# First version of the DLRM tower: one-hot row picks for eight resident tables, indirect gathers for the rest, pairwise products and a three-layer MLP, on hand-synchronised engine streams

A Trainium2 kernel in raw Bass, reviewed for correctness before it was run.

## The reference

~~~python
import numpy as np
import jax
import jax.numpy as jnp
def _softmax(x, axis=-1):
    return jax.nn.softmax(x, axis=axis)
def _gelu(x):
    return jax.nn.gelu(x, approximate=True)
def _silu(x):
    return jax.nn.silu(x)
def _sigmoid(x):
    return jax.nn.sigmoid(x)
def _layernorm(x, axis=-1, eps=1e-05):
    m = jnp.mean(x, axis=axis, keepdims=True)
    v = jnp.var(x, axis=axis, keepdims=True)
    return (x - m) / jnp.sqrt(v + eps)
def _scatter_add(tgt, idx, src, axis=0):
    return tgt.at[idx].add(src)
def _segment_sum(src, seg, n):
    return jax.ops.segment_sum(src, seg, n)
kernel_name = 'mk_dlrm_tower_d1_rec_r8_82cdd1'
def setup_inputs(seed: int=0):
    np.random.seed(seed)
    _w = jnp.asarray
    def _rec_inputs():
        import jax
        import jax.numpy as jnp
        _tk = jax.random.key(seed)
        ids = jnp.stack([jax.random.randint(jax.random.fold_in(_tk, 200 + f), (2048,), 0, v, jnp.int32) for f, v in enumerate([1250, 1250, 1250, 12500, 1250, 12500, 1000, 125000, 12500, 12500, 12500, 1000, 1000, 1250, 1000, 1000, 12500, 1000, 12500, 12500, 1250, 1000, 1250, 1250, 1000, 1000])], axis=1)
        tbl_0 = 0.05 * jax.random.normal(jax.random.fold_in(_tk, 500 + 0), (1250, 128), jnp.float32)
        tbl_1 = 0.05 * jax.random.normal(jax.random.fold_in(_tk, 500 + 1), (1250, 128), jnp.float32)
        tbl_2 = 0.05 * jax.random.normal(jax.random.fold_in(_tk, 500 + 2), (1250, 128), jnp.float32)
        tbl_3 = 0.05 * jax.random.normal(jax.random.fold_in(_tk, 500 + 3), (12500, 128), jnp.float32)
        tbl_4 = 0.05 * jax.random.normal(jax.random.fold_in(_tk, 500 + 4), (1250, 128), jnp.float32)
        tbl_5 = 0.05 * jax.random.normal(jax.random.fold_in(_tk, 500 + 5), (12500, 128), jnp.float32)
        tbl_6 = 0.05 * jax.random.normal(jax.random.fold_in(_tk, 500 + 6), (1000, 128), jnp.float32)
        tbl_7 = 0.05 * jax.random.normal(jax.random.fold_in(_tk, 500 + 7), (125000, 128), jnp.float32)
        tbl_8 = 0.05 * jax.random.normal(jax.random.fold_in(_tk, 500 + 8), (12500, 128), jnp.float32)
        tbl_9 = 0.05 * jax.random.normal(jax.random.fold_in(_tk, 500 + 9), (12500, 128), jnp.float32)
        tbl_10 = 0.05 * jax.random.normal(jax.random.fold_in(_tk, 500 + 10), (12500, 128), jnp.float32)
        tbl_11 = 0.05 * jax.random.normal(jax.random.fold_in(_tk, 500 + 11), (1000, 128), jnp.float32)
        tbl_12 = 0.05 * jax.random.normal(jax.random.fold_in(_tk, 500 + 12), (1000, 128), jnp.float32)
        tbl_13 = 0.05 * jax.random.normal(jax.random.fold_in(_tk, 500 + 13), (1250, 128), jnp.float32)
        tbl_14 = 0.05 * jax.random.normal(jax.random.fold_in(_tk, 500 + 14), (1000, 128), jnp.float32)
        tbl_15 = 0.05 * jax.random.normal(jax.random.fold_in(_tk, 500 + 15), (1000, 128), jnp.float32)
        tbl_16 = 0.05 * jax.random.normal(jax.random.fold_in(_tk, 500 + 16), (12500, 128), jnp.float32)
        tbl_17 = 0.05 * jax.random.normal(jax.random.fold_in(_tk, 500 + 17), (1000, 128), jnp.float32)
        tbl_18 = 0.05 * jax.random.normal(jax.random.fold_in(_tk, 500 + 18), (12500, 128), jnp.float32)
        tbl_19 = 0.05 * jax.random.normal(jax.random.fold_in(_tk, 500 + 19), (12500, 128), jnp.float32)
        tbl_20 = 0.05 * jax.random.normal(jax.random.fold_in(_tk, 500 + 20), (1250, 128), jnp.float32)
        tbl_21 = 0.05 * jax.random.normal(jax.random.fold_in(_tk, 500 + 21), (1000, 128), jnp.float32)
        tbl_22 = 0.05 * jax.random.normal(jax.random.fold_in(_tk, 500 + 22), (1250, 128), jnp.float32)
        tbl_23 = 0.05 * jax.random.normal(jax.random.fold_in(_tk, 500 + 23), (1250, 128), jnp.float32)
        tbl_24 = 0.05 * jax.random.normal(jax.random.fold_in(_tk, 500 + 24), (1000, 128), jnp.float32)
        tbl_25 = 0.05 * jax.random.normal(jax.random.fold_in(_tk, 500 + 25), (1000, 128), jnp.float32)
        _rk = jax.random.fold_in(_tk, 7)
        r_dense_x = -0.000514642 + 1.00011 * jax.random.normal(jax.random.fold_in(_rk, 101), (2048, 128), jnp.float32)
        W_top1 = 0.0456912 * jax.random.normal(jax.random.fold_in(_tk, 801), (479, 512), jnp.float32)
        W_top2 = 0.0441942 * jax.random.normal(jax.random.fold_in(_tk, 802), (512, 256), jnp.float32)
        W_top3 = 0.0625 * jax.random.normal(jax.random.fold_in(_tk, 803), (256, 1), jnp.float32)
        b_top1 = jnp.zeros((512,), jnp.float32)
        b_top2 = jnp.zeros((256,), jnp.float32)
        return (r_dense_x, ids, tbl_0, tbl_1, tbl_2, tbl_3, tbl_4, tbl_5, tbl_6, tbl_7, tbl_8, tbl_9, tbl_10, tbl_11, tbl_12, tbl_13, tbl_14, tbl_15, tbl_16, tbl_17, tbl_18, tbl_19, tbl_20, tbl_21, tbl_22, tbl_23, tbl_24, tbl_25, W_top1, b_top1, W_top2, b_top2, W_top3)
    r_dense_x, ids, tbl_0, tbl_1, tbl_2, tbl_3, tbl_4, tbl_5, tbl_6, tbl_7, tbl_8, tbl_9, tbl_10, tbl_11, tbl_12, tbl_13, tbl_14, tbl_15, tbl_16, tbl_17, tbl_18, tbl_19, tbl_20, tbl_21, tbl_22, tbl_23, tbl_24, tbl_25, W_top1, b_top1, W_top2, b_top2, W_top3 = _rec_inputs()
    def _L0_rec_setup():
        import jax, jax.numpy as jnp
        import numpy as np
        F = 26
        D = 128
        B = 2048
        _TRIU_I, _TRIU_J = np.triu_indices(F + 1, k=1)
        _TRIU_I = jnp.asarray(_TRIU_I)
        _TRIU_J = jnp.asarray(_TRIU_J)
        key = jax.random.key(seed)
        k1, k2 = jax.random.split(key)
        sparse_x = jax.random.normal(k1, (B, F, D), dtype=jnp.float32)
        dense_x = jax.random.normal(k2, (B, D), dtype=jnp.float32)
        return {'sparse_x': sparse_x, 'dense_x': dense_x}
    _L0_rec_all = _L0_rec_setup()
    _L0_rec_in = {k: v for k, v in _L0_rec_all.items() if k in ()}
    del _L0_rec_all
    return {'r_dense_x': r_dense_x, 'ids': ids, 'tbl_0': tbl_0, 'tbl_1': tbl_1, 'tbl_2': tbl_2, 'tbl_3': tbl_3, 'tbl_4': tbl_4, 'tbl_5': tbl_5, 'tbl_6': tbl_6, 'tbl_7': tbl_7, 'tbl_8': tbl_8, 'tbl_9': tbl_9, 'tbl_10': tbl_10, 'tbl_11': tbl_11, 'tbl_12': tbl_12, 'tbl_13': tbl_13, 'tbl_14': tbl_14, 'tbl_15': tbl_15, 'tbl_16': tbl_16, 'tbl_17': tbl_17, 'tbl_18': tbl_18, 'tbl_19': tbl_19, 'tbl_20': tbl_20, 'tbl_21': tbl_21, 'tbl_22': tbl_22, 'tbl_23': tbl_23, 'tbl_24': tbl_24, 'tbl_25': tbl_25, 'W_top1': W_top1, 'b_top1': b_top1, 'W_top2': W_top2, 'b_top2': b_top2, 'W_top3': W_top3}
def reference(r_dense_x, ids, tbl_0, tbl_1, tbl_2, tbl_3, tbl_4, tbl_5, tbl_6, tbl_7, tbl_8, tbl_9, tbl_10, tbl_11, tbl_12, tbl_13, tbl_14, tbl_15, tbl_16, tbl_17, tbl_18, tbl_19, tbl_20, tbl_21, tbl_22, tbl_23, tbl_24, tbl_25, W_top1, b_top1, W_top2, b_top2, W_top3):
    import jax
    import jax.numpy as jnp
    def _L0_rec_ref(sparse_x, dense_x):
        import jax, jax.numpy as jnp
        import numpy as np
        F = 26
        D = 128
        B = 2048
        _TRIU_I, _TRIU_J = np.triu_indices(F + 1, k=1)
        _TRIU_I = jnp.asarray(_TRIU_I)
        _TRIU_J = jnp.asarray(_TRIU_J)
        combined = jnp.concatenate([sparse_x, dense_x[:, None, :]], axis=1)
        interact = jnp.einsum('bfd,bgd->bfg', combined, combined)
        return interact[:, _TRIU_I, _TRIU_J]
    e = jnp.stack([tbl_0[ids[:, 0]], tbl_1[ids[:, 1]], tbl_2[ids[:, 2]], tbl_3[ids[:, 3]], tbl_4[ids[:, 4]], tbl_5[ids[:, 5]], tbl_6[ids[:, 6]], tbl_7[ids[:, 7]], tbl_8[ids[:, 8]], tbl_9[ids[:, 9]], tbl_10[ids[:, 10]], tbl_11[ids[:, 11]], tbl_12[ids[:, 12]], tbl_13[ids[:, 13]], tbl_14[ids[:, 14]], tbl_15[ids[:, 15]], tbl_16[ids[:, 16]], tbl_17[ids[:, 17]], tbl_18[ids[:, 18]], tbl_19[ids[:, 19]], tbl_20[ids[:, 20]], tbl_21[ids[:, 21]], tbl_22[ids[:, 22]], tbl_23[ids[:, 23]], tbl_24[ids[:, 24]], tbl_25[ids[:, 25]]], axis=1)
    z = _L0_rec_ref(e, r_dense_x)
    z = z.reshape(z.shape[0], -1)
    h = jnp.concatenate([z, r_dense_x], axis=1)
    h = jnp.maximum(h @ W_top1 + b_top1, 0.0)
    h = jnp.maximum(h @ W_top2 + b_top2, 0.0)
    y = h @ W_top3
    return y
_drawn_inputs = setup_inputs
def setup_inputs(seed=0):
    import zlib
    import numpy as np
    out = dict(_drawn_inputs(seed))
    spreads = {'b_top1': (0.0, 0.1), 'b_top2': (0.0, 0.1)}
    factors = {}
    for name, (base, spread) in spreads.items():
        noise = np.random.default_rng([zlib.crc32(name.encode()), seed]).standard_normal(out[name].shape)
        drawn = base * np.exp(spread * noise) if base else spread * noise
        out[name] = jnp.asarray(drawn.astype(out[name].dtype))
    for name, factor in factors.items():
        out[name] = (out[name] * factor).astype(out[name].dtype)
    return out
~~~

## The kernel

A first version; none has passed the check yet.

The kernel computes the whole recommendation tower in eight blocks of 256 samples. Eight 1000-row tables stay in SBUF as high and low `f32r` halves, and their rows are picked by one-hot matmuls; the other 18 features come by indirect DMA and PE transposes. Pairwise products of four samples at a time go through a DRAM scratch that lays the 351 pairs out on partitions. The MLP of block `b - 1` runs beside block `b`, and counting semaphores per ring let every engine run ahead safely.

~~~python
from contextlib import ExitStack
import concourse.bass as bass
import numpy as np
from concourse import mybir
B, D, F = 2048, 128, 27
SIZES = [1250, 1250, 1250, 12500, 1250, 12500, 1000, 125000, 12500, 12500, 12500, 1000, 1000,
         1250, 1000, 1000, 12500, 1000, 12500, 12500, 1250, 1000, 1250, 1250, 1000, 1000]
P = 128
NB, TL, Q, G = 8, 2, 4, 32
C = B // NB
ROWS, CH = 125, 8
NT = 8
RESIDENT = [f for f in range(26) if SIZES[f] == ROWS * CH][:NT]
GATHERED = [f for f in range(26) if f not in RESIDENT]
NG = len(GATHERED)
ORDER = RESIDENT + GATHERED + [26]
FP = 32
H1, H2 = 512, 256
PAIRS = F * (F - 1) // 2
ZI, ZD = 9, 13
ZROWS = ZI * ZD
ZC = PAIRS // ZROWS
def pair_rows():
    flat = [28 * i + d for i in range(F - 1) for d in range(1, ZD + 1)]
    flat += [28 * i + 14 for i in range(PAIRS - len(flat))]
    return flat
def w1_order():
    def row(a, b):
        a, b = min(a, b), max(a, b)
        return a * (F - 1) - a * (a - 1) // 2 + b - a - 1
    rows = [row(ORDER[r // F], ORDER[r % F]) for r in pair_rows()]
    return np.array(rows + list(range(PAIRS, PAIRS + D)))
def build(nc, dense, ids, tables, w1, b1, w2, b2, w3, y):
    fp32, f32r, fp16, i32 = mybir.dt.float32, mybir.dt.float32r, mybir.dt.float16, mybir.dt.int32
    ALU, ACT = mybir.AluOpType, mybir.ActivationFunctionType
    scratch = nc.dram_tensor("scratch", (F * F, C), fp32, kind="Internal").ap()
    ids_v = ids.rearrange("(b q t g) f -> b t g q f", b=NB, q=Q, t=TL)
    dense_v = dense.rearrange("(b q t g) d -> b t g q d", b=NB, q=Q, t=TL)
    with ExitStack() as ctx:
        def sb(name, shape, dt=fp32):
            return ctx.enter_context(nc.sbuf_tensor(name, shape, dt))
        def ps(name, shape, dt=fp32):
            return ctx.enter_context(nc.psum_tensor(name, shape, dt))
        def sem(name):
            return ctx.enter_context(nc.semaphore(name))
        ident = sb("ident", [P, P])
        ident16 = sb("ident16", [P, P], fp16)
        rowid = sb("rowid", [P, CH])
        ids_all = sb("ids_all", [P, NB, TL, 26], i32)
        idx = sb("idx", [P, TL, 26], i32)
        ids16 = sb("ids16", [P, TL, NT], fp16)
        idb = sb("idb", [P, 2, 2, C], fp16)
        stage = sb("stage", [P, 2, CH * D])
        tab_hi = sb("tab_hi", [P, NT, CH, D], f32r)
        tab_lo = sb("tab_lo", [P, NT, CH, D], f32r)
        onehot = sb("onehot", [P, CH, C], f32r)
        rows = sb("rows", [P, TL, NG + 1, D])
        et = sb("et", [P, TL, P, FP])
        zc = sb("zc", [P, F, TL * G])
        z = sb("z", [P, ZC, C])
        dense_t = sb("dense_t", [P, C])
        w1s = sb("w1s", [P, ZC + 1, H1])
        w2s = sb("w2s", [P, H1 // P, H2])
        w3s = sb("w3s", [P, H2 // P])
        b1s = sb("b1s", [P, H1 // P])
        b2s = sb("b2s", [P, H2 // P])
        h1 = sb("h1", [P, H1 // P, C])
        h2 = sb("h2", [P, H2 // P, C])
        ys = sb("ys", [1, B])
        ring_t = [ps(f"ring_t{i}", [P, 512]) for i in range(2)]
        ring_m = [ps(f"ring_m{i}", [P, 512]) for i in range(2)]
        ring_g = [ps(f"ring_g{i}", [P, 8, P]) for i in range(2)]
        def feature(t, slot, n=1):
            return et[:, t, :, slot:slot + n].rearrange("d s f -> d f s")
        consts_ready = sem("consts_ready")
        memset_done = sem("memset_done")
        idents_ready = sem("idents_ready")
        ids_loaded = sem("ids_loaded")
        idx_loaded = [sem(f"idx_loaded{t}") for t in range(TL)]
        dense_loaded = [sem(f"dense_loaded{t}") for t in range(TL)]
        gathered = [sem(f"gathered{t}") for t in range(TL)]
        table_loaded = [sem(f"table_loaded{i}") for i in range(2)]
        weights_loaded = sem("weights_loaded")
        hi_ready = sem("hi_ready")
        lo_ready = sem("lo_ready")
        ids16_ready = sem("ids16_ready")
        onehot_ready = sem("onehot_ready")
        onehot_used = sem("onehot_used")
        t_full, t_free = sem("t_full"), sem("t_free")
        m_full, m_free = sem("m_full"), sem("m_free")
        g_full, g_act, g_dve = sem("g_full"), sem("g_act"), sem("g_dve")
        dense_t_ready = sem("dense_t_ready")
        scratch_written = sem("scratch_written")
        z_loaded = sem("z_loaded")
        y_stored = sem("y_stored")
        PAIR = NT // 2
        TU = (NG + 1 + 3) // 4
        NTU = PAIR + TL * TU
        GU = G // 8
        MU = 4
        ZDMA = 4
        def t_use(b, k):
            return b * NTU + k
        def transposed(b, t):
            return t_use(b, PAIR + (t + 1) * TU)
        def m_use(b, k):
            return k if isinstance(b, int) and b == 0 else b * (PAIR + MU) - MU + k
        def mlp_use(b, k):
            return m_use(b + 1, PAIR + k)
        def mlp_full(b, k):
            return b * MU + k + 1
        def g_use(b, t, u):
            return b * (TL * GU) + t * GU + u
        def early(n, depth):
            return isinstance(n, int) and n < depth
        block = ctx.enter_context(nc.Block())
        @block.sync
        def _(sp):
            def load_idx(b, t):
                sp.dma_start(idx[:, t, :], ids_v[b, t]).then_inc(idx_loaded[t], 16)
            def load_dense(b, t):
                sp.dma_start(rows[:, t, NG, :], dense_v[b, t]).then_inc(dense_loaded[t], 16)
            for t in range(TL):
                load_idx(0, t)
            with sp.Fori(0, NB) as b:
                for t in range(TL):
                    sp.dma_start(ids_all[:, b, t, :], ids_v[b, t]).then_inc(ids_loaded, 16)
            for t in range(TL):
                load_dense(0, t)
            for j, f in enumerate(RESIDENT):
                if j >= 2:
                    sp.wait_ge(hi_ready, j - 1)
                    sp.wait_ge(lo_ready, j - 1)
                src = tables[f].rearrange("(p c) d -> p (c d)", c=CH)
                sp.dma_start(stage[0:112, j % 2, :], src[0:112]).then_inc(table_loaded[j % 2], 16)
                sp.dma_start(stage[112:ROWS, j % 2, :], src[112:ROWS]).then_inc(table_loaded[j % 2], 16)
            sp.dma_start(w1s[0:ZROWS, 0:ZC, :], w1[0:PAIRS].rearrange("(k p) n -> p k n", p=ZROWS)).then_inc(weights_loaded, 16)
            sp.dma_start(w1s[:, ZC, :], w1[PAIRS:PAIRS + D]).then_inc(weights_loaded, 16)
            sp.dma_start(w2s[:, :, :], w2.rearrange("(k p) n -> p k n", p=P)).then_inc(weights_loaded, 16)
            sp.dma_start(w3s[:, :], w3).then_inc(weights_loaded, 16)
            sp.dma_start(b1s[:, :], b1).then_inc(weights_loaded, 16)
            sp.dma_start(b2s[:, :], b2).then_inc(weights_loaded, 16)
            def exchange(b):
                sp.wait_ge(g_act, (b + 1) * TL * GU)
                sp.wait_ge(g_dve, (b + 1) * TL * GU)
                if not early(b, 1):
                    sp.wait_ge(z_loaded, b * ZDMA * 16)
                for q in range(Q):
                    sp.dma_start(scratch.rearrange("(i j) c -> i j c", j=F)[:, :, q * TL * G:(q + 1) * TL * G],
                                 zc[32 * q:32 * q + F, :, :]).then_inc(scratch_written, 16)
                sp.wait_ge(scratch_written, (b + 1) * Q * 16)
                if not early(b, 1):
                    sp.wait_ge(m_full, mlp_full(b - 1, 1))
                base = scratch[0:1, :].offset
                for k in range(ZC):
                    n = min(ZI, F - 1 - ZI * k)
                    src = bass.AP(scratch.tensor, base + (28 * ZI * k + 1) * C, [[28 * C, n], [C, ZD], [1, C]])
                    sp.dma_start(z[0:n * ZD, k, :], src).then_inc(z_loaded, 16)
                src = bass.AP(scratch.tensor, base + 14 * C, [[28 * C, ZD], [1, C]])
                sp.dma_start(z[ZROWS - ZD:ZROWS, ZC - 1, :], src).then_inc(z_loaded, 16)
            def one_block(b):
                for t in range(TL):
                    sp.wait_ge(gathered[t], (b + 1) * NG * 16)
                    load_idx(b + 1, t)
                for t in range(TL):
                    sp.wait_ge(t_full, transposed(b, t))
                    load_dense(b + 1, t)
                exchange(b)
            one_block(0)
            with sp.Fori(1, NB - 1) as b:
                one_block(b)
            exchange(NB - 1)
            sp.wait_ge(m_free, mlp_use(NB - 1, MU - 1) + 1)
            sp.dma_start(y.rearrange("s o -> o s"), ys[:, :]).then_inc(y_stored, 16)
            sp.wait_ge(y_stored, 16)
        @block.gpsimd
        def _(pool):
            pool.memset(ident[:, :], 0.0).then_inc(memset_done, 1)
            pool.iota(rowid[:, :], pattern=[[1, CH]], base=0, channel_multiplier=CH,
                      allow_small_or_imprecise_dtypes=True).then_inc(consts_ready, 1)
            pool.wait_ge(memset_done, 1)
            pool.affine_select(out=ident[:, :], in_=ident[:, :], compare_op=ALU.not_equal, fill=1.0,
                               base=0, pattern=[[-1, P]], channel_multiplier=1).then_inc(consts_ready, 1)
            def gather(b, t):
                pool.wait_ge(idx_loaded[t], (b + 1) * 16)
                if not early(b, 1):
                    pool.wait_ge(t_full, transposed(b - 1, t))
                for k, f in enumerate(GATHERED):
                    pool.indirect_dma_start(
                        out=rows[:, t, k, :], out_offset=None, in_=tables[f],
                        in_offset=bass.IndirectOffsetOnAxis(ap=idx[:, t, NT + k:NT + k + 1], axis=0),
                    ).then_inc(gathered[t], 16)
            for t in range(TL):
                gather(0, t)
            with pool.Fori(1, NB) as b:
                for t in range(TL):
                    gather(b, t)
        @block.tensor
        def _(pe):
            def t_bank(n, k):
                if not early(n, 2):
                    pe.wait_ge(t_free, n - 1)
                return ring_t[k % 2]
            def m_bank(n, k):
                if not early(n, 2):
                    pe.wait_ge(m_free, n - 1)
                return ring_m[k % 2]
            def spread_ids(b, jj):
                bank = t_bank(t_use(b, jj), jj)
                for h in range(2):
                    for t in range(TL):
                        col = (h * TL + t) * P
                        last = nc.tensor.matmul(bank[:, col:col + P],
                                                ids16[:, t, 2 * jj + h:2 * jj + h + 1].to_broadcast([P, P]),
                                                ident16[:, :], start=True, stop=True)
                last.then_inc(t_full, 1)
            def pick_rows(b, jj):
                bank = m_bank(m_use(b, jj), jj)
                for h in range(2):
                    j = 2 * jj + h
                    if early(b, 1):
                        pe.wait_ge(hi_ready, j + 1)
                        pe.wait_ge(lo_ready, j + 1)
                    out = bank[:, h * C:(h + 1) * C]
                    for c in range(CH):
                        pe.wait_ge(onehot_ready, (b * NT + j) * CH + c + 1)
                        nc.tensor.matmul(out, tab_hi[0:ROWS, j, c, :], onehot[0:ROWS, c, :],
                                         start=(c == 0), stop=False)
                        last = nc.tensor.matmul(out, tab_lo[0:ROWS, j, c, :], onehot[0:ROWS, c, :],
                                                start=False, stop=(c == CH - 1))
                        last.then_inc(onehot_used, 1)
            def one_hots(b):
                pe.wait_ge(ids16_ready, b + 1)
                spread_ids(b, 0)
                for jj in range(PAIR):
                    if jj + 1 < PAIR:
                        spread_ids(b, jj + 1)
                    pick_rows(b, jj)
            def tile(b, t):
                pe.wait_ge(gathered[t], (b + 1) * NG * 16)
                pe.wait_ge(dense_loaded[t], (b + 1) * 16)
                for u in range(TU):
                    k = PAIR + t * TU + u
                    bank = t_bank(t_use(b, k), k)
                    for f in range(4 * u, min(4 * u + 4, NG + 1)):
                        last = nc.tensor.transpose(bank[:, (f % 4) * P:(f % 4 + 1) * P], rows[:, t, f, :], ident[:, :])
                    last.then_inc(t_full, 1)
            def products(b, t):
                pe.wait_ge(t_free, transposed(b, t))
                if t == 0:
                    pe.wait_ge(m_free, m_use(b, PAIR))
                for u in range(GU):
                    n = g_use(b, t, u)
                    if not early(n, 2):
                        pe.wait_ge(g_act, n - 1)
                        pe.wait_ge(g_dve, n - 1)
                    for k in range(8):
                        four = et[:, t, (8 * u + k) * Q:(8 * u + k + 1) * Q, :]
                        last = nc.tensor.matmul(ring_g[u % 2][:, k, 0:Q * F], four.rearrange("d s f -> d (s f)"),
                                                four[:, :, 0:F], start=True, stop=True)
                    last.then_inc(g_full, 1)
            def mlp(b):
                pe.wait_ge(z_loaded, (b + 1) * ZDMA * 16)
                pe.wait_ge(dense_t_ready, (b + 1) * TL)
                for k in range(2):
                    bank = m_bank(mlp_use(b, k), k)
                    for o in (2 * k, 2 * k + 1):
                        out, cols = bank[:, (o % 2) * C:(o % 2 + 1) * C], slice(o * P, (o + 1) * P)
                        for i in range(ZC):
                            nc.tensor.matmul(out, w1s[0:ZROWS, i, cols], z[0:ZROWS, i, :], start=(i == 0), stop=False)
                        last = nc.tensor.matmul(out, w1s[:, ZC, cols], dense_t[:, :], start=False, stop=True)
                    last.then_inc(m_full, 1)
                bank = m_bank(mlp_use(b, 2), 2)
                pe.wait_ge(m_free, mlp_use(b, 2))
                for o in range(H2 // P):
                    for i in range(H1 // P):
                        last = nc.tensor.matmul(bank[:, o * C:(o + 1) * C], w2s[:, i, o * P:(o + 1) * P], h1[:, i, :],
                                                start=(i == 0), stop=(i == H1 // P - 1))
                last.then_inc(m_full, 1)
                pe.wait_ge(m_free, mlp_use(b, 3))
                for i in range(H2 // P):
                    last = nc.tensor.matmul(ring_m[1][0:1, 0:C], w3s[:, i:i + 1], h2[:, i, :],
                                            start=(i == 0), stop=(i == H2 // P - 1))
                last.then_inc(m_full, 1)
            def tiles(b):
                tile(b, 0)
                tile(b, 1)
                products(b, 0)
                products(b, 1)
            pe.wait_ge(idents_ready, 2)
            pe.wait_ge(consts_ready, 2)
            one_hots(0)
            tiles(0)
            pe.wait_ge(weights_loaded, 6 * 16)
            with pe.Fori(1, NB) as b:
                one_hots(b)
                mlp(b - 1)
                tiles(b)
            mlp(NB - 1)
        @block.scalar
        def _(act):
            def copy_ids(b, jj):
                act.wait_ge(t_full, t_use(b, jj) + 1)
                n = b * PAIR + jj
                if not early(n, 2):
                    act.wait_ge(onehot_ready, (n - 1) * 2 * CH)
                nc.scalar.copy(idb[:, jj % 2, :, :].rearrange("p h c -> p (h c)"), ring_t[jj % 2][:, :]).then_inc(t_free, 1)
            def copy_picked(b, jj):
                act.wait_ge(onehot_used, (b * NT + 2 * jj + 2) * CH)
                src = ring_m[jj % 2][:, :].rearrange("d (h t s) -> d h t s", h=2, t=TL)
                for t in range(TL):
                    last = nc.scalar.copy(feature(t, 2 * jj, 2), src[:, :, t, :])
                last.then_inc(m_free, 1)
            def copy_transposed(b, t):
                for u in range(TU):
                    k = PAIR + t * TU + u
                    act.wait_ge(t_full, t_use(b, k) + 1)
                    nf = min(4, NG + 1 - 4 * u)
                    nc.scalar.copy(feature(t, NT + 4 * u, nf),
                                   ring_t[k % 2][:, 0:nf * P].rearrange("d (f s) -> d f s", f=nf)).then_inc(t_free, 1)
            def copy_products(b, t):
                if t == 0 and not early(b, 1):
                    act.wait_ge(scratch_written, b * Q * 16)
                for u in range(GU):
                    act.wait_ge(g_full, g_use(b, t, u) + 1)
                    for q in (0, 1):
                        last = nc.scalar.copy(
                            zc[32 * q:32 * q + F, :, t * G + 8 * u:t * G + 8 * u + 8].rearrange("i j s -> i s j"),
                            ring_g[u % 2][32 * q:32 * q + F, :, F * q:F * (q + 1)])
                    last.then_inc(g_act, 1)
            def mlp(b):
                for k in range(2):
                    act.wait_ge(m_full, mlp_full(b, k))
                    for o in (2 * k, 2 * k + 1):
                        last = nc.scalar.activation(h1[:, o, :], ring_m[k % 2][:, (o % 2) * C:(o % 2 + 1) * C], ACT.Relu,
                                                    bias=b1s[:, o:o + 1])
                    last.then_inc(m_free, 1)
                act.wait_ge(m_full, mlp_full(b, 2))
                for o in range(H2 // P):
                    last = nc.scalar.activation(h2[:, o, :], ring_m[0][:, o * C:(o + 1) * C], ACT.Relu, bias=b2s[:, o:o + 1])
                last.then_inc(m_free, 1)
                act.wait_ge(m_full, mlp_full(b, 3))
                nc.scalar.copy(ys[0:1, bass.ds(b * C, C)], ring_m[1][0:1, 0:C]).then_inc(m_free, 1)
            def one_hots(b):
                copy_ids(b, 0)
                for jj in range(PAIR):
                    if jj + 1 < PAIR:
                        copy_ids(b, jj + 1)
                    copy_picked(b, jj)
            def tiles(b):
                for t in range(TL):
                    copy_transposed(b, t)
                for t in range(TL):
                    copy_products(b, t)
            for j in range(NT):
                act.wait_ge(table_loaded[j % 2], 32 * (j // 2 + 1))
                nc.scalar.copy(tab_hi[0:ROWS, j, :, :].rearrange("p c d -> p (c d)"), stage[0:ROWS, j % 2, :]).then_inc(hi_ready, 1)
            one_hots(0)
            tiles(0)
            act.wait_ge(weights_loaded, 6 * 16)
            with act.Fori(1, NB) as b:
                one_hots(b)
                mlp(b - 1)
                tiles(b)
            mlp(NB - 1)
        @block.vector
        def _(dve):
            def cast_ids(b):
                if not early(b, 1):
                    dve.wait_ge(t_full, t_use(b - 1, PAIR))
                nc.vector.tensor_copy(ids16[:, :, :], ids_all[:, b, :, 0:NT]).then_inc(ids16_ready, 1)
            def compare(b):
                for j in range(NT):
                    if j % 2 == 0:
                        dve.wait_ge(t_free, t_use(b, j // 2) + 1)
                    for c in range(CH):
                        n = (b * NT + j) * CH + c
                        if not early(n, CH):
                            dve.wait_ge(onehot_used, n - CH + 1)
                        nc.vector.tensor_scalar(onehot[0:ROWS, c, :], idb[0:ROWS, (j // 2) % 2, j % 2, :],
                                                     rowid[0:ROWS, c:c + 1], None, ALU.is_equal).then_inc(onehot_ready, 1)
            def copy_dense(b, t):
                dve.wait_ge(t_free, transposed(b, t))
                if t == 0 and not early(b, 1):
                    dve.wait_ge(m_full, mlp_full(b - 1, 1))
                nc.vector.tensor_copy(dense_t[:, :].rearrange("d (q t g) -> d q t g", q=Q, t=TL)[:, :, t, :],
                                      et[:, t, :, F - 1].rearrange("d (g q) -> d q g", q=Q)).then_inc(dense_t_ready, 1)
            def copy_products(b, t):
                if t == 0 and not early(b, 1):
                    dve.wait_ge(scratch_written, b * Q * 16)
                for u in range(GU):
                    dve.wait_ge(g_full, g_use(b, t, u) + 1)
                    for q in (2, 3):
                        last = nc.vector.tensor_copy(
                            zc[32 * q:32 * q + F, :, t * G + 8 * u:t * G + 8 * u + 8].rearrange("i j s -> i s j"),
                            ring_g[u % 2][32 * q:32 * q + F, :, F * q:F * (q + 1)])
                    last.then_inc(g_dve, 1)
            def one_block(b):
                cast_ids(b)
                compare(b)
                for t in range(TL):
                    copy_dense(b, t)
                for t in range(TL):
                    copy_products(b, t)
            nc.vector.memset(et[:, :, :, F:FP], 0.0).then_inc(idents_ready, 1)
            dve.wait_ge(consts_ready, 2)
            nc.vector.tensor_copy(ident16[:, :], ident[:, :]).then_inc(idents_ready, 1)
            for j in range(NT):
                dve.wait_ge(hi_ready, j + 1)
                nc.vector.tensor_tensor(tab_lo[0:ROWS, j, :, :].rearrange("p c d -> p (c d)"), stage[0:ROWS, j % 2, :],
                                        tab_hi[0:ROWS, j, :, :].rearrange("p c d -> p (c d)").bitcast(fp32),
                                        ALU.subtract).then_inc(lo_ready, 1)
            dve.wait_ge(ids_loaded, NB * TL * 16)
            one_block(0)
            with dve.Fori(1, NB) as b:
                one_block(b)
def kernel(**inputs):
    import concourse.bacc as _bacc
    from concourse.bass_utils import run_bass_kernel_spmd as _run
    nc = _bacc.Bacc("TRN2", target_bir_lowering=False, num_devices=1)
    arrays, args = {}, {}
    def give(name, a):
        a = np.ascontiguousarray(a)
        arrays[f"in_{name}"] = a
        args[name] = nc.dram_tensor(f"in_{name}", a.shape, mybir.dt.from_np(a.dtype), kind="ExternalInput").ap()
        return args[name]
    tables = [give(f"tbl_{f}", inputs[f"tbl_{f}"]) for f in range(26)]
    dense = give("r_dense_x", inputs["r_dense_x"])
    ids = give("ids", np.asarray(inputs["ids"])[:, ORDER[:26]])
    w1 = give("W_top1", np.asarray(inputs["W_top1"])[w1_order()])
    w2 = give("W_top2", inputs["W_top2"])
    b1, b2, w3 = (give(n, np.asarray(inputs[n]).reshape(-1, P).T) for n in ("b_top1", "b_top2", "W_top3"))
    y = nc.dram_tensor("out_y", (B, 1), mybir.dt.float32, kind="ExternalOutput").ap()
    build(nc, dense, ids, tables, w1, b1, w2, b2, w3, y)
    r = _run(nc, [arrays], core_ids=[0])
    return r.results[0]["out_y"]
~~~

## The check

The check is the build for the chip, then a run in the instruction-level simulator with its race detector on. The run must end, and the outputs must be finite and agree with the reference within bounds. The ways it can end:

A. it passes
B. a data race: two accesses to the same memory (SBUF, PSUM or DRAM) that nothing orders, a PSUM bank conflict among them
C. a semaphore race: a wait that different increments can meet, or an increment or clear that is not ordered with a wait and can change what the wait sees
D. deadlock or hang: instructions wait on each other for ever, whether the build finds the cycle, the simulator stops, or the run times out
E. NaN or inf turns up in an output or on the way
F. wrong values: finite, but they differ from the reference by more than the check allows
G. a read of memory that was never written or still holds another tile's data, or an access out of bounds
H. the build refuses the kernel: no space, an operand or instruction that the hardware rules do not allow, or a check of the builder such as low-precision accumulation
I. the chip stops the program with an error

## The review, before the run

**Ring_m counts (least trusted).** `ring_m` is shared by row picks and the MLP. `m_bank` waits `m_free >= n - 1`, where n is the running use number.
- `PAIR = 4` and `MU = 4`. Block 0 has only picks, so they are uses 0..3.
- Trip b of `pe.Fori(1, NB)` runs `one_hots(b)` and then `mlp(b - 1)`. `m_use(b, k)` gives 8b-4+k, so trip 1 picks are 4..7 and `mlp(0)` is 8..11. Trip 7 picks are 52..55 and `mlp(6)` is 56..59. All of these match the real order.
- The trailing `mlp(NB - 1)` follows no picks, so its real uses are 60..63. `mlp_use(7, k)` is `m_use(8, PAIR + k)` = 64 - 4 + 4 + k = 64 + k. The formula counts four picks of a block 8 that does not exist.

Increments of `m_free` come only from ScalarE: 4 per block from `copy_picked` (32) and 4 per `mlp` (32), so 64 in all. When PE enters `mlp(7)`, at most 32 + 28 = 60 have happened. `m_bank(64, 0)` waits for 63. ScalarE is then at `act.wait_ge(m_full, mlp_full(7, 0))`, which needs PE's next matmul, so neither moves. Sync's wait on `m_free`, `mlp_use(NB - 1, MU - 1) + 1`, is 68, above the 64 that can ever arrive. No path closes this.

**Other counts, checked.**
- `ring_t`: `NTU` = 4 + 2·5 = 14, even, so `k % 2` agrees with the running number; `t_free >= n - 1` is right in every block.
- `ring_g`: 8 uses per block. PE waits for both `g_act` and `g_dve` at n-1.
- `onehot`: slot c is reused 8 compares later behind `onehot_used >= n - CH + 1`. `idb`: `(n - 1) * 2 * CH` covers pair n-2.
- `ids16`: rewritten after `t_use(b - 1, PAIR)`, when the previous block's spreads are done.
- `products` waits `m_use(b, PAIR)`: 4 for block 0, 8b later. Both are correct.
- `m_full`: 4 per MLP, matching `mlp_full`.

**DMA buffers.** `idx` is reloaded only after all 18 gathers (`NG * 16`), and `rows` after `transposed`. `stage` waits on both `hi_ready` and `lo_ready`. Scratch is rewritten after `z_loaded` at 64 per block, `z` after layer 1 of the previous MLP, and `zc` after `scratch_written`. Shared DMA semaphores are awaited only at full totals.

**Races.** ScalarE and VectorE read the same `ring_g` banks, but on quadrants 0-1 and 2-3. The Trainium skill's "PSUM — Partial Sum Buffer" page says different quadrants of a bank do not collide. `et` writes for block b follow PE work that follows the last reads of block b-1. The pad memset precedes everything through `idents_ready`.

**PSUM groups.** Two groups share a bank in picks and layers 1 and 2, but the first finishes before the second starts. PSUM is exactly 8 banks.

**Layout.** Slots 28i+d for d = 1..13, plus 13 at distance 14, cover all 351 pairs once. The wrapped ones have distance 28-d. `w1_order` matches the `z` rows: 117 × 3, the last chunk 104 + 13. Sample order `(q t g)` agrees between ids, scratch columns, `dense_t` and output.

**Reads and numerics.** All 27 slots and the five pads of `et` are written. `z` is read only on 0:117, tables only on 0:125. Ids below 1000 are exact in fp16, and hi plus lo restores near-fp32 rows. SBUF use is about 172 KiB per partition.

**Build doubts.** DMA pairs such as `idx[:, t, :]` against `ids_v[b, t]` ([128, 26] against [32, 4, 26]), and matmul outputs of 108 columns against a [4, 27] moving operand, rely on equal element counts being accepted. Register-valued waits and indices also need support. These could fail earlier, but look deliberate and are used consistently.

Chances: A 2%, B 4%, C 2%, D 83%, E 1%, F 1%, G 1%, H 5%, I 1%.

Forecast: D

## The result

The version deadlocked.

~~~text
DeadlockException: Deadlock detected!
simulate(): machine quiescent with 47 timeline(s) still parked — deadlock:
  core 0 I-1451: parked on DeviceAcquire { device: Engine { engine: PE, component: WAIT_STAGE }, role: OTHER, parts: DeviceParts { mask: 65535, mode: 0 } }
  core 0 I-1451: parked on SemWait { wait: SyncWait { sync_type: semaphore, id: 121, ant_name: Some("m_free"), wait_mode: sem_ge_imm, wait_value: Some(63), wait_reg: None }, receive_overhead_ns: 29 }
  core 0 I-1452: parked on DeviceAcquire { device: Engine { engine: PE, component: WAIT_STAGE }, role: OTHER, parts: DeviceParts { mask: 65535, mode: 0 } }
  core 0 I-1453: parked on DeviceAcquire { device: Engine { engine: PE, component: WAIT_STAGE }, role: OTHER, parts: DeviceParts { mask: 65535, mode: 0 } }
  core 0 I-1454: parked on DeviceAcquire { device: Engine { engine: PE, component: WAIT_STAGE }, role: OTHER, parts: DeviceParts { mask: 65535, mode: 0 } }
  core 0 I-1455: parked on DeviceAcquire { device: Engine { engine: PE, component: WAIT_STAGE }, role: OTHER, parts: DeviceParts { mask: 65535, mode: 0 } }
  core 0 I-1456: parked on DeviceAcquire { device: Engine { engine: PE, component: WAIT_STAGE }, role: OTHER, parts: DeviceParts { mask: 65535, mode: 0 } }
  core 0 I-1457: parked on DeviceAcquire { device: Engine { engine: PE, component: WAIT_STAGE }, role: OTHER, parts: DeviceParts { mask: 65535, mode: 0 } }
  core 0 I-1458: parked on DeviceAcquire { device: Engine { engine: PE, component: WAIT_STAGE }, role: OTHER, parts: DeviceParts { mask: 65535, mode: 0 } }
  core 0 I-1460: parked on DeviceAcquire { device: Engine { engine: PE, component: ISSUE_QUEUE }, role: OTHER, parts: DeviceParts { mask: 65535, mode: 0 } }
  core 0 I-1754: parked on SemWait { wait: SyncWait { sync_type: semaphore, id: 120, ant_name: Some("m_full"), wait_mode: sem_ge_imm, wait_value: Some(29), wait_reg: None }, receive_overhead_ns: 8 }
  core 0 I-1755: parked on DeviceAcquire { device: Engine { engine: Activation, component: WAIT_STAGE }, role: OTHER, parts: DeviceParts { mask: 65535, mode: 0 } }
  core 0 I-1757: parked on DeviceAcquire { device: Engine { engine: Activation, component: WAIT_STAGE }, role: OTHER, parts: DeviceParts { mask: 65535, mode: 0 } }
  core 0 I-1758: parked on DeviceAcquire { device: Engine { engine: Activation, component: WAIT_STAGE }, role: OTHER, parts: DeviceParts { mask: 65535, mode: 0 } }
  core 0 I-1760: parked on DeviceAcquire { device: Engine { engine: Activation, component: WAIT_STAGE }, role: OTHER, parts: DeviceParts { mask: 65535, mode: 0 } }
[cut]
~~~

## The repair

A later version passed the same check. Against the failing version:

~~~diff
--- before.py
+++ after.py
@@ -80,6 +80,7 @@
         dense_loaded = [sem(f"dense_loaded{t}") for t in range(TL)]
         gathered = [sem(f"gathered{t}") for t in range(TL)]
         table_loaded = [sem(f"table_loaded{i}") for i in range(2)]
+        tiles_begun = sem("tiles_begun")
         weights_loaded = sem("weights_loaded")
         hi_ready = sem("hi_ready")
         lo_ready = sem("lo_ready")
@@ -106,7 +107,8 @@
         def m_use(b, k):
             return k if isinstance(b, int) and b == 0 else b * (PAIR + MU) - MU + k
         def mlp_use(b, k):
-            return m_use(b + 1, PAIR + k)
+            last = isinstance(b, int) and b == NB - 1
+            return m_use(b + 1, k if last else PAIR + k)
         def mlp_full(b, k):
             return b * MU + k + 1
         def g_use(b, t, u):
@@ -185,6 +187,7 @@
                 pool.wait_ge(idx_loaded[t], (b + 1) * 16)
                 if not early(b, 1):
                     pool.wait_ge(t_full, transposed(b - 1, t))
+                pool.sem_inc(tiles_begun, 1)
                 for k, f in enumerate(GATHERED):
                     pool.indirect_dma_start(
                         out=rows[:, t, k, :], out_offset=None, in_=tables[f],
~~~

## Which parts matter

Each of these was run through the same check:

- only the part of the repair at lines 83 to 83 (from `weights_loaded = sem("weights_loaded")`) of the failing version: deadlocked, as before
- only the part of the repair at lines 109 to 109 (from `return m_use(b + 1, PAIR + k)`) of the failing version: passed the check

## Why

The fault is in `mlp_use`, which computes `m_use(b + 1, PAIR + k)`. It numbers the uses of `ring_m` for the MLP of block b as if the four row picks of block b+1 always came first. Inside `with pe.Fori(1, NB) as b:` that holds, because `one_hots(b)` runs before `mlp(b - 1)`. It does not hold for the trailing `mlp(NB - 1)`, since there is no block 8 to pick rows for.

The real uses are counted as follows, with `PAIR = 4` and `MU = 4`.
- Block 0 has picks 0 to 3.
- In trip b, the picks are 8b-4 to 8b-1 and the MLP is 8b to 8b+3. Trip 7 therefore ends at use 59.
- The trailing MLP really has uses 60 to 63. The formula gives `m_use(8, 4 + k)` = 64 - 4 + 4 + k = 64 + k, four too many.

In code order, PE enters `mlp(NB - 1)`, passes the waits on `z_loaded` and `dense_t_ready`, and calls `m_bank(mlp_use(b, k), k)` with n = 64. That issues `pe.wait_ge(m_free, n - 1)`, a wait for 63, ahead of the matmuls whose last one raises `m_full`. ScalarE enters its own `mlp(NB - 1)` at `act.wait_ge(m_full, mlp_full(b, k))`, which is 7·4 + 0 + 1 = 29, ahead of the activations that raise `m_free`.

By then `m_free` has 32 increments from `copy_picked` and 28 from seven MLPs, 60 in all. `m_full` has 28.

So PE waits for increments of `m_free` that only ScalarE can make, and ScalarE waits for an increment of `m_full` that only PE can make. The printed part of the tool's message names these two semaphore waits: `m_free` with `wait_value: Some(63)` and `m_full` with `wait_value: Some(29)`. The other parked entries printed are acquires of a wait stage or an issue queue on the same two engines.

The later waits were also wrong. The second layer-1 bank would ask for 64. Sync's `mlp_use(NB - 1, MU - 1) + 1` asks for 68, while at most 64 increments of `m_free` exist in the whole program.

The cure is the `mlp_use` change. For a constant b equal to `NB - 1` it returns `m_use(b + 1, k)` = 60 + k.
- The two layer-1 banks then wait for 59 and 60, both already met.
- Layer 2 waits for 61 and 62, which ScalarE's two layer-1 releases provide.
- The last layer waits for 63, and sync for 64.

In the loop `b - 1` is a loop value and not an `int`, so the other trips keep their numbers. This is a real repair: every wait numbered by `mlp_use` again names the release of the use it depends on, and no ordering is dropped. Applied alone, this part passed the check.

The `tiles_begun` lines have nothing to do with the fault. The declaration alone deadlocked as before, and the diff adds no wait on that semaphore. The hunk with `pool.sem_inc(tiles_begun, 1)` was not run by itself, but the passing run of the `mlp_use` part did without it.

The printed message is cut, so it does not show sync parked on 68, and it does not print the value `m_free` had reached. The figure of 60 comes from counting the code.

## On a chip

Yes, a chip would hang too: the code makes PE wait for a 63rd `m_free` increment and ScalarE for a 29th `m_full` increment, and each can come only from the other. The Trainium skill's "Debugging Trainium Hangs" page lists unsatisfiable semaphore waits among the causes of kernel hangs and describes the execute timeout that follows; a run on a chip is not run.

## The review in hindsight

The review named the fault and the right letter. The deciding step was listing the real uses of `ring_m` beside the formula up to the tail: "The trailing `mlp(NB - 1)` follows no picks, so its real uses are 60..63", against 64 + k from `mlp_use`. It then bounded the increments at 60 and placed ScalarE at `mlp_full(7, 0)`. The tool's two values, 63 and 29, are the ones those expressions give.

Checking the loop trips alone would have cleared the code, because trips 1 and 7 agree with the formula. The review also found that sync's wait for 68 on `m_free` exceeds the 64 increments in the whole program, which is a quick proof that the kernel cannot end. The cut message does not show that wait.

Its build doubts about operand shapes and about register-valued waits and indices did not come true: the simulator reached the trailing MLP, and the later version passed the check with those lines unchanged.

## What to carry to other kernels

When a use number is a closed formula over a software-pipelined loop, evaluate it in the code before the loop, in the first and last trips, and in the code after the loop, and compare it with the uses really issued there. A trailing stage that runs without its usual partner can shift the count. Also compare, for each semaphore, the largest value any wait names with the total amount the program adds to it (each DMA here adds 16); from a start of zero, a larger `wait_ge` can never be met.
